# A change to a kernel

A Trainium2 kernel in Tile. Each change is traced through the code before it is run; then its result is given, and at the end why.

## The inputs

From the reference program:

~~~python
kernel_name = 'mk_sandwich_d1_jaxref_r2_48c96b'
~~~

The reference program's inputs, by name, type and shape:

~~~text
L0_attn_r: float32 [8, 2048, 512]
L0_attn_B_re: float32 [64]
L0_attn_B_im: float32 [64]
L0_attn_C_re: float32 [512, 64]
L0_attn_C_im: float32 [512, 64]
L0_attn_P_re: float32 [64]
L0_attn_P_im: float32 [64]
L0_attn_Q_re: float32 [64]
L0_attn_Q_im: float32 [64]
L0_attn_diag_re: float32 [64]
L0_attn_diag_im: float32 [64]
L0_attn_step: float32 [1]
L0_attn_D: float32 [1]
L0_ffn_wf: float32 [512, 512]
L0_ffn_uf: float32 [512, 512]
L0_ffn_bf: float32 [512]
L0_ffn_wi: float32 [512, 512]
L0_ffn_ui: float32 [512, 512]
L0_ffn_bi: float32 [512]
L0_ffn_wc: float32 [512, 512]
L0_ffn_uc: float32 [512, 512]
L0_ffn_bc: float32 [512]
L0_ffn_wo: float32 [512, 512]
L0_ffn_uo: float32 [512, 512]
L0_ffn_bo: float32 [512]
L0_ffn_in_c: float32 [512]
~~~

## The kernel

This version passes the check below. Parts that the changes do not touch are left out, as marked.

~~~python
import math
from contextlib import ExitStack
import numpy as np
import concourse.bass as bass
import concourse.tile as tile
from concourse import mybir
from concourse._compat import with_exitstack
F16 = mybir.dt.float16
F32 = mybir.dt.float32
I32 = mybir.dt.int32
AF = mybir.ActivationFunctionType
ALU = mybir.AluOpType
AX = mybir.AxisListType
PSUM = bass.MemoryType.PSUM
DRAM = bass.MemoryType.DRAM
P = 128
L = 2048
H = 512
NB = 8
NS = 64
NJ = L // P
G = 32
NG = H // G
GB = G * NB
HS = 16
EPS = 1e-5
SC = 32.0
SW = 64.0
# ... lines 29 to 34 stand in the diff
def s4_gated_block(ctx, tc, a, dbg=None):
    nc = tc.nc
    V, S, T, Q = nc.vector, nc.scalar, nc.tensor, nc.gpsimd
    dma = nc.sync.dma_start
    const = ctx.enter_context(tc.tile_pool(name="const", bufs=1))
    dram = ctx.enter_context(tc.tile_pool(name="dram", bufs=1, space=DRAM))
    kpad = dram.tile([2, H // HS, 2 * P, HS], F16, name="kpad")
    y_d = dram.tile([NJ, P, H // HS, NB, HS], F32, name="y_d")
    x1_d = dram.tile([NJ, P, NB, H], F32, name="x1_d")
    cst = const.tile([P, 2 * P + 3 * NJ + 2], F32, name="cst")
    dma(out=cst, in_=a["consts"])
    ident = cst[:, 0:P]
    jmat = cst[:, P : 2 * P]
    ccos = cst[:, 2 * P : 2 * P + NJ]
    csin = cst[:, 2 * P + NJ : 2 * P + 2 * NJ]
    cnco = cst[:, 2 * P + 2 * NJ : 2 * P + 3 * NJ]
    sg = cst[:, 2 * P + 3 * NJ : 2 * P + 3 * NJ + 1]
    nsg = cst[:, 2 * P + 3 * NJ + 1 : 2 * P + 3 * NJ + 2]
    kctx = ExitStack()
    kp = kctx.enter_context(tc.tile_pool(name="kp", bufs=1))
    pcol = kp.tile([P, 10], F32, name="pcol")
    dma(out=pcol, in_=a["pcol"])
    def col(i):
        return pcol[:, i : i + 1]
    at16 = kp.tile([P, 2, P], F16, name="at16")
    bm16 = kp.tile([P, 2, P], F16, name="bm16")
    aps = kp.tile([P, LEV + 1, 2, P], F16, name="aps")
    ch16 = kp.tile([P, 2, H], F16, name="ch16")
    unsc = const.tile([P, 1], F32, name="unsc")
    def split(hi, lo, src):
# ... lines 65 to 71 stand in the diff
    ectx, mctx, rctx, pctx = ExitStack(), ExitStack(), ExitStack(), ExitStack()
    ce = ectx.enter_context(tc.tile_pool(name="ce", bufs=1))
    cm = mctx.enter_context(tc.tile_pool(name="cm", bufs=1))
# ... lines 75 to 100 stand in the diff
        lim = lamb[:, None, NS:].to_broadcast([P, NQ, NS])
        nco = cnco[:, :, None].to_broadcast([P, NQ, NS])
        sth = sp.tile([P, NQ], F32, name="sth")
        V.tensor_scalar(sth, csin, rhs_, None, ALU.mult)
        dre, dim = dri[:, 0], dri[:, 1]
        V.tensor_tensor(dim, nco, lim, ALU.mult)
        Q.tensor_tensor(dre, nco, lre, ALU.mult)
# ... lines 108 to 120 stand in the diff
        for i, (x1, x2) in enumerate(((B1, B2), (P1, P2))):
            V.tensor_scalar(sb2, col(x2), col(QIM), sg, ALU.mult, ALU.mult)
# ... lines 123 to 178 stand in the diff
        av = sp.tile([2, 2, NS], F32, name="av")
        tav = sp.tile([2, 2, NS], F32, name="tav")
        V.tensor_scalar(tav[:, 0, :], dgp[:, 1, :], s1i[:, 1, :], None, ALU.mult)
# ... lines 182 to 193 stand in the diff
        dge = sp.tile([P, 2, 1], F32, name="dge")
# ... lines 195 to 317 stand in the diff
        wpool[n] = ctx.enter_context(tc.tile_pool(name=f"fw{n}", bufs=bufs, side="right", reuse_waits="tile"))
    def weight_load(w, k, n):
        wls[w, k] = wpool[n].tile([P, 2, H], F32, name="wl")
        d = dma(out=wls[w, k], in_=a["wt"][w, k : k + 2].rearrange("k p m -> p k m"))
        if w in WORDER[6:]:
            tc.keep_in_program_order(d)
    def weight_split(w, k, n):
        if w not in wts:
            i = WORDER.index(w)
            wts[w] = wpool[0 if i < 2 else 1 if i < 6 else 3].tile([P, 2, KT, H], F16, name=f"w{w}", bufs=1)
        hi, lo, wl = wts[w][:, 0, k : k + 2], wts[w][:, 1, k : k + 2], wls.pop((w, k))
        S.activation(hi, wl, AF.Copy, scale=SW)
        V.scalar_tensor_tensor(lo, wl, SW, hi, ALU.mult, ALU.subtract)
    def mm3(out, w, x, start=True, stop=True):
# ... lines 332 to 337 stand in the diff
            yrow[q, cj, tp] = FE.tile([P, H // HS, 2, HS], F32, name=f"y{cj}", bufs=1)
# ... lines 339 to 386 stand in the diff
                xg = cr.tile([P, JQ, NB, G], F32, name="xg")
                dma(out=xg, in_=a["xr"][jq * JQ : (jq + 1) * JQ, :, g].rearrange("j p b h -> p j b h"))
                xgs[g, jq] = xg
        def norm_x(g, jp, part):
            if g not in us or not 0 <= jp < NJ // JP:
                return
            j0 = jp * JP
            js = slice(j0, j0 + JP)
            u, xg = us[g], xgs[g, j0 // JQ][:, j0 % JQ : j0 % JQ + JP]
            x3, xv = xg.rearrange("p j b h -> p (j b) h"), xg.rearrange("p j b h -> p j h b")
            bc = lambda m: m[:, js, :].rearrange("p j b -> p (j b)")[:, :, None].to_broadcast([P, JP * NB, G])
            if part == 0:
                Q.tensor_tensor(x3, x3, bc(mu1), ALU.subtract)
            elif part == 1:
                V.tensor_tensor(x3, x3, bc(rs1), ALU.mult)
            elif part == 2:
                S.activation(u[:, js, 0], xv, AF.Copy)
            else:
                Q.tensor_tensor(u[:, js, 1], xv, u[:, js, 0], ALU.subtract)
        def chain_in(g, j):
            if j == 0:
                xs_[g] = (ce, cb)[g % 2].tile([P, NJ - 1, 2, GB], F16, name="x", bufs=1)
            u = us[g].rearrange("p j i h b -> p j i (h b)")
            pxs[g, j] = px.tile([P, GB], F32, name="pxt")
            mm3(pxs[g, j], lambda i: bm16[:, i, :], lambda i: u[:, j, i, :], stop=(j == 0))
        def chain_step(g, j):
            x, pxt = xs_[g], pxs.pop((g, j))
            if j:
                mm3(pxt, lambda i: at16[:, i, :], lambda i: x[:, j - 1, i, :], start=False)
            split(x[:, j, 0, :], x[:, j, 1, :], pxt)
# ... lines 417 to 423 stand in the diff
                m = cb.tile([P, 2, P, HS], F16, name="m", bufs=4)
                Q.tensor_copy(m[:, :, 0:4, :], mb[:, :, :, sl * HS : (sl + 1) * HS])
                ms[sl] = m
        def tap_step(sl, lv, k):
            m, n = ms[sl], 1 << lv
            kw = min(n, 512 // HS)
            pmt = pm_.tile([P, 512], F32, name="pmt")
            pv = pmt[:, 0 : kw * HS]
            mm3(pv, lambda i: aps[:, lv, i, :], lambda i: m[:, i, k : k + kw, :].rearrange("p k h -> p (k h)"))
            split(m[:, 0, n + k : n + k + kw, :].rearrange("p k h -> p (k h)"),
                  m[:, 1, n + k : n + k + kw, :].rearrange("p k h -> p (k h)"), pv)
        def tap_steps(g):
            steps = [(lv, k) for lv in range(2, LEV) for k in range(0, 1 << lv, min(1 << lv, 512 // HS))]
            return [(sl, lv, k) for lv, k in steps for sl in (2 * g, 2 * g + 1)]
        def conv_mm(g, c):
            u, x = us[g], xs_[g]
            if c % 2 == 0:
                pys[g] = py.tile([P, 4, NJ * NB], F32, name="pyt")
            for hg in (2 * c, 2 * c + 1):
                sl, hm = 2 * g + hg // HS, hg % HS
                t0, m = t0s[sl], ms[sl]
                o = pys[g][:, hg % 4, :]
                mm3(o, lambda i: t0[:, i, :, hm], lambda i: u[:, :, i, hg, :], stop=False)
                mm3(o[:, NB:], lambda i: m[:, i, :, hm], lambda i: x[:, :, i, hg * NB : (hg + 1) * NB], start=False)
        def conv_out(g, c4):
            h4 = c4 * 4 % HS
            if h4 == 0:
                ys[g] = cb.tile([P, NJ * NB, HS], F32, name="y")
            y = ys[g]
            S.activation(y[:, :, h4 : h4 + 4].rearrange("p c h -> p h c"), pys[g], AF.Gelu, scale=unsc)
            if h4 == HS - 4:
                sl = (g * G + c4 * 4) // HS
                dma(out=y_d[:, :, sl].rearrange("j p b h -> p j (b h)"), in_=y.rearrange("p (j b) h -> p j (b h)", b=NB))
        def conv_last(g):
            u, x, JH = us[g], xs_[g], NJ // 2
            yt = {}
            for j0 in (0, JH):
                for sl in (2 * g, 2 * g + 1):
                    t0, m = t0s[sl], ms[sl]
                    if j0 == 0:
                        yt[sl] = cb.tile([P, 2, JH * NB, HS], F32, name="y")
                    y = yt[sl][:, j0 // JH]
                    for h8 in range(0, HS, 8):
                        pyt = py.tile([P, 8, JH * NB], F32, name="pyt")
                        for hm in range(h8, h8 + 8):
                            hg = sl % 2 * HS + hm
                            o, c = pyt[:, hm - h8], NB if j0 == 0 else 0
                            mm3(o, lambda i: t0[:, i, :, hm], lambda i: u[:, j0 : j0 + JH, i, hg, :], stop=False)
                            mm3(o[:, c:], lambda i: m[:, i, :, hm],
                                lambda i: x[:, max(j0 - 1, 0) : j0 + JH - 1, i, hg * NB : (hg + 1) * NB], start=False)
                        S.activation(y[:, :, h8 : h8 + 8].rearrange("p c h -> p h c"), pyt, AF.Gelu, scale=unsc)
                    d = dma(out=y_d[j0 : j0 + JH, :, sl].rearrange("j p b h -> p j (b h)"), in_=y.rearrange("p (j b) h -> p j (b h)", b=NB))
                if j0 == 0:
                    with tc.issue_after(d.ins):
# ... lines 478 to 500 stand in the diff
        wjobs = {
            1: {4 * i: (wa[i - 1 : i] if i else [], wa[i : i + 1]) for i in range(4)},
            2: {1: (wa[3:], [])},
            NG - 2: {i + i // 2: ([], wb[i : i + 1]) for i in range(8)},
        }
        for i in range(8):
# ... lines 507 to 513 stand in the diff
                rctx.close()
                open_weights(1, 1)
            if not nxt:
                ectx.close()
                FR = ctx.enter_context(tc.tile_pool(name="fr", bufs=1, side="right", reuse_waits="tile"))
                fcol = FR.tile([P, 4, KT], F32, name="fcol")
                dma(out=fcol, in_=a["fcol"])
                bo = FR.tile([P, H], F32, name="bo")
                dma(out=bo, in_=a["bo"])
                for cj in range(2):
                    yload(0, cj, 0, slice(2 * g - 2, 2 * g))
            with tc.manual_schedule(engines=MAN):
                if ahead:
                    load_taps(g + 1)
                    if g == NG - 2:
                        mctx.close()
                        FE = ctx.enter_context(tc.tile_pool(name="fe", bufs=1, side="right", reuse_waits="tile"))
                        for cj in range(2):
                            yload(0, cj, 0, slice(0, 2 * g))
                    taps = tap_steps(g + 1)
                    chain_in(g + 1, 0)
                if nn:
                    load_x(g + 2)
                if not nxt:
                    conv_last(g)
                    continue
                for s_ in range(NJ):
                    if ahead and s_ < NJ - 1:
                        chain_step(g + 1, s_)
                    if s_ % 2 == 0 and s_:
                        conv_out(g, s_ // 2 - 1)
                    conv_mm(g, s_)
                    if ahead and 1 <= s_ <= 12:
                        tap_step(*taps[s_ - 1])
                    if ahead and s_ < NJ - 2:
                        chain_in(g + 1, s_ + 1)
                    k = s_ // 2
                    if nn:
                        for part, lag in ((0, 0), (2, 1)) if s_ % 2 == 0 else ((1, 0), (3, 1)):
                            norm_x(g + 2, k - lag, part)
                        if s_ == NJ - 1:
                            norm_x(g + 2, k, 2)
                            norm_x(g + 2, k, 3)
# ... lines 557 to 561 left out
                conv_out(g, NJ // 2 - 1)
    kctx.close()
    FT = ctx.enter_context(tc.tile_pool(name="ft", bufs=2, reuse_waits="tile"))
    FW2 = wpool[3] = ctx.enter_context(tc.tile_pool(name="fw3", bufs=1, reuse_waits="tile"))
    pz = ctx.enter_context(tc.tile_pool(name="pz", bufs=1, space=PSUM, reuse_waits="tile"))
    pg = ctx.enter_context(tc.tile_pool(name="pg", bufs=3, space=PSUM, reuse_waits="tile"))
    def lnstat(src, tag):
        n = len(src)
        st = FT.tile([P, n, 6], F32, name="st" + tag)
        mv = FT.tile([P, n, 2], F32, name="mv" + tag, bufs=4)
        for i, v in enumerate(src):
            V.bn_stats(st[:, i], v)
        for i in range(n):
            V.bn_aggr(mv[:, i], st[:, i])
        rs = FT.tile([P, n], F32, name="rs" + tag, bufs=4)
        V.tensor_scalar(rs, mv[:, :, 1], EPS, None, ALU.add)
        Q.tensor_tensor(rs, rs, nhalf[:, 0:n], ALU.pow)
        return [(mv[:, i, 0:1], rs[:, i : i + 1]) for i in range(n)]
    x1s, xts, xns, c16, cst_ = {}, {}, {}, {}, {}
    NQB = NJ // 2
    BP = 2 * P
    def prep(q, t, cjs=(0, 1)):
# ... lines 584 to 586 left out
        xv, yv = {}, {}
        for cj in cjs:
            r = FR.tile([P, H], F32, name=f"xr{cj}")
            dma(out=r, in_=a["r"][t, (2 * q + cj) * P : (2 * q + cj + 1) * P])
            xv[cj] = r.rearrange("p (g h) -> p g h", h=HS)
            yv[cj] = yrow[q, cj, t // 2][:, :, t % 2]
        for cj, (mu, rs) in zip(cjs, lnstat(yv.values(), "y")):
            x1 = x1s[q, t, cj] = FT.tile([P, H], F32, name="x1", bufs=4)
            x1v = x1.rearrange("p (g h) -> p g h", h=HS)
            V.tensor_scalar(x1v, yv[cj], mu, rs, ALU.subtract, ALU.mult)
# ... lines 597 to 603 left out
    def turn(q, t, cjs=(0, 1)):
# ... lines 605 to 607 left out
        for cj in cjs:
            xn = xns.pop((q, t, cj))
            pt = pz.tile([P, KT, P], F32, name="pt", tag="pz" if (q, cj) == (0, 1) else "pt")
            for k in range(KT):
                T.transpose(pt[:, k], xn[:, k * P : (k + 1) * P], ident)
            cs = slice(cj * P, (cj + 1) * P)
            split(xt[:, 0, :, cs], xt[:, 1, :, cs], pt)
    def scan(q, t, mr=range(KT)):
        xt = xts[q, t]
        for m in mr:
            ms = slice(m * P, (m + 1) * P)
# ... lines 619 to 628 left out
            bs = bias if t else bias0
# ... lines 630 to 650 left out
    def last(q):
        for cj in range(2):
            cs = slice(cj * P, (cj + 1) * P)
# ... lines 654 to 659 left out
    def head(q, t):
        hv = []
        for cj in range(2):
            cs = slice(cj * P, (cj + 1) * P)
# ... lines 664 to 679 left out
    bias = FR.tile([P, 3, KT], F32, name="bias")
# ... lines 681 to 688 left out
    with tc.manual_schedule(engines=MAN):
# ... lines 690 to 784 left out
~~~

## The check

Each version is built for the chip and then run in the instruction-level simulator with its race detector on. The run must end, and the outputs must be finite and agree with the reference within bounds. A version can fail by a data race, a semaphore race, a deadlock, NaN or inf, wrong values, a read of memory that it has not written, or a refusal by the build. The simulator fills memory that was never written with NaN and refuses most reads of bytes that still belong to an earlier tile. Tile gives a tile its slot at its first write; tiles of one tag take their slots in the order in which the code first writes them, while other ready work may be reordered; a deadlock over slots is found when the kernel is built.

## Change 1, to the kernel above

~~~diff
--- before.py
+++ after.py
@@ -29,6 +29,7 @@
 LEV = 7
 TCKW = dict(schedule_with_timeline_sim=True)
 KT = H // P
+NP1 = 2
 ND = (2, 2, 3, 3, 3, 3) + (5, 5) * 5
 QRE, QIM, B1, B2, P1, P2, LRE, LIM, STEP, DD = range(10)
 @with_exitstack
@@ -65,7 +66,6 @@
         S.activation(hi, src, AF.Copy)
         V.tensor_tensor(lo, src, hi, ALU.subtract)
     nhalf = const.tile([P, NB], F32, name="nhalf")
-    V.memset(nhalf, -0.5)
     mu1 = kp.tile([P, NJ, NB], F32, name="mu1")
     rs1 = kp.tile([P, NJ, NB], F32, name="rs1")
     cb = kctx.enter_context(tc.tile_pool(name="cb", bufs=2))
@@ -75,26 +75,45 @@
     cr = rctx.enter_context(tc.tile_pool(name="cr", bufs=2))
     xp = pctx.enter_context(tc.tile_pool(name="xs", bufs=2, side="right"))
     pm_ = kctx.enter_context(tc.tile_pool(name="pm", bufs=2, space=PSUM))
-    with ExitStack() as sctx:
-        sp = sctx.enter_context(tc.tile_pool(name="setup", bufs=1, side="right"))
-        ps = sctx.enter_context(tc.tile_pool(name="setup_ps", bufs=2, space=PSUM))
-        lamb = sp.tile([P, 2 * NS], F32, name="lamb")
-        dma(out=lamb, in_=a["lamb"])
-        prow = sp.tile([2, 3, 2, NS], F32, name="prow")
-        dma(out=prow, in_=a["prow"])
-        sg2 = sp.tile([2, 2], F32, name="sg2")
-        dma(out=sg2, in_=a["sg2"])
-        NQ = NJ
-        dri = cb.tile([P, 2, NQ, NS], F32, name="dri", tag="m", bufs=4)
-        ck = cb.tile([P, 3, H], F32, name="ck", tag="t0", bufs=3)
-        craw, cs, kk = ck[:, 0], ck[:, 1], ck[:, 2]
-        khz = cb.tile([P, 3, H], F16, name="khz", tag="t0", bufs=3)
-        kh, zz = khz[:, 0:2], khz[:, 2]
-        nc.scalar.dma_start(out=craw, in_=a["ct"])
-        stc = sp.tile([P, 1], F32, name="stc")
-        V.tensor_scalar(stc, col(STEP), 1e-6, None, ALU.max)
-        hs = sp.tile([P, 1], F32, name="hs")
-        V.tensor_scalar(hs, stc, 0.5, None, ALU.mult)
+    sctx = ExitStack()
+    sp = sctx.enter_context(tc.tile_pool(name="setup", bufs=1, side="right"))
+    ps = sctx.enter_context(tc.tile_pool(name="setup_ps", bufs=2, space=PSUM))
+    lamb = sp.tile([P, 2 * NS], F32, name="lamb")
+    dma(out=lamb, in_=a["lamb"])
+    prow = sp.tile([2, 3, 2, NS], F32, name="prow")
+    dma(out=prow, in_=a["prow"])
+    sg2 = sp.tile([2, 2], F32, name="sg2")
+    dma(out=sg2, in_=a["sg2"])
+    NQ = NJ
+    dri = cb.tile([P, 2, NQ, NS], F32, name="dri", tag="m", bufs=4)
+    ck = cb.tile([P, 3, H], F32, name="ck", tag="t0", bufs=3)
+    craw, cs, kk = ck[:, 0], ck[:, 1], ck[:, 2]
+    kh = cb.tile([P, 2, H], F16, name="kh", tag="t0", bufs=3)
+    sq16 = cb.tile([P, 16, P], F32, name="sq16", tag="t0", bufs=3)
+    vv = sq16[:, LEV + 1]
+    stc = sp.tile([P, 1], F32, name="stc")
+    hs = sp.tile([P, 1], F32, name="hs")
+    hneg = sp.tile([P, 1], F32, name="hneg")
+    mx = sp.tile([P, 2], F32, name="mx")
+    def cinv(out, z, n, tag):
+        w = z.shape[-1]
+        sq = sp.tile([n, 2, w], F32, name="sq" + tag)
+        V.tensor_tensor(sq, z, z, ALU.mult)
+        den = sp.tile([n, w], F32, name="den" + tag)
+        V.tensor_tensor(den, sq[:, 0, :], sq[:, 1, :], ALU.add)
+        V.reciprocal(den, den)
+        V.tensor_tensor(out[:, 0, :], z[:, 0, :], den, ALU.mult)
+        V.scalar_tensor_tensor(out[:, 1, :], z[:, 1, :], -1.0, den, ALU.mult, ALU.mult)
+    def cmul(out, x, y, n, tag):
+        w = x.shape[-1]
+        t1 = sp.tile([n, 2, w], F32, name="t1" + tag, tag=f"t1_{n}_{w}")
+        t2 = sp.tile([n, 2, w], F32, name="t2" + tag, tag=f"t2_{n}_{w}")
+        V.tensor_tensor(t1, x, y, ALU.mult)
+        V.tensor_tensor(out[:, 0, :], t1[:, 0, :], t1[:, 1, :], ALU.subtract)
+        V.tensor_tensor(t2[:, 0, :], x[:, 0, :], y[:, 1, :], ALU.mult)
+        V.tensor_tensor(t2[:, 1, :], x[:, 1, :], y[:, 0, :], ALU.mult)
+        V.tensor_tensor(out[:, 1, :], t2[:, 0, :], t2[:, 1, :], ALU.add)
+    def spectral():
         rhs_ = sp.tile([P, 1], F32, name="rhs_")
         V.reciprocal(rhs_, hs)
         lre = lamb[:, None, 0:NS].to_broadcast([P, NQ, NS])
@@ -108,13 +127,8 @@
         V.tensor_tensor(dim, dim, sth[:, :, None].to_broadcast([P, NQ, NS]), ALU.add)
         dss = cb.tile([P, 2, NQ, NS], F32, name="dss", tag="m", bufs=4)
         dsq, dsr = dss[:, 0], dss[:, 1]
+        S.activation(dsr, dre, AF.Square)
         S.activation(dsq, dim, AF.Square)
-        S.activation(dsr, dre, AF.Square)
-        V.tensor_tensor(dsq, dsq, dsr, ALU.add)
-        V.reciprocal(dsq, dsq)
-        dcat = cb.tile([P, NQ, 2, NS], F32, name="dcat", tag="m", bufs=4)
-        Q.tensor_tensor(dcat[:, :, 0, :], dre, dsq, ALU.mult)
-        V.tensor_tensor(dcat[:, :, 1, :], dim, dsq, ALU.mult)
         wc = sp.tile([P, 4], F32, name="wc")
         tw = sp.tile([P, 1], F32, name="tw")
         sb2 = sp.tile([P, 1], F32, name="sb2")
@@ -123,56 +137,99 @@
             V.scalar_tensor_tensor(wc[:, 2 * i : 2 * i + 1], col(x1), col(QRE), sb2, ALU.mult, ALU.add)
             V.tensor_scalar(tw, col(x2), col(QRE), nsg, ALU.mult, ALU.mult)
             V.scalar_tensor_tensor(wc[:, 2 * i + 1 : 2 * i + 2], col(x1), col(QIM), tw, ALU.mult, ALU.add)
+        yield
+        V.tensor_tensor(dsq, dsq, dsr, ALU.add)
+        V.reciprocal(dsq, dsq)
+        dcat = cb.tile([P, NQ, 2, NS], F32, name="dcat", tag="m", bufs=4)
+        Q.tensor_tensor(dcat[:, :, 0, :], dre, dsq, ALU.mult)
+        V.tensor_tensor(dcat[:, :, 1, :], dim, dsq, ALU.mult)
+        yield
         dT = cb.tile([P, NQ, P], F32, name="dT", tag="m", bufs=4)
         for q in range(0, NQ, 4):
             ptr = ps.tile([P, 4, P], F32, name="ptr")
             for i in range(4):
                 T.transpose(ptr[:, i, :], dcat[:, q + i].rearrange("p c n -> p (c n)"), ident)
+            yield
             (S.copy if q % 8 else V.tensor_copy)(dT[:, q : q + 4, :], ptr)
         pk = ps.tile([P, NQ, 4], F32, name="pk", tag="ptr")
         for q in range(NQ):
             T.matmul(pk[:, q, :], lhsT=dT[:, q, :], rhs=wc, start=True, stop=True)
+        e2i = sp.tile([P, 2, NQ], F32, name="e2i")
+        V.tensor_copy(e2i, cst[:, 2 * P : 2 * P + 2 * NJ].rearrange("p (c q) -> p c q", c=2))
+        r8 = sp.tile([P, NQ, 8], F32, name="r8")
+        V.tensor_copy(r8[:, :, 0:2].rearrange("p q c -> p c q"), e2i)
+        V.tensor_copy(r8[:, :, 4], csin)
+        V.tensor_copy(r8[:, :, 5], cnco)
+        cf = sp.tile([P, 4], F32, name="cf")
+        V.tensor_scalar(cf[:, 0:1], col(B1), 1.0 / L, None, ALU.mult)
+        V.tensor_scalar(cf[:, 1:2], col(B2), sg, 1.0 / L, ALU.mult, ALU.mult)
+        V.tensor_scalar(cf[:, 2:3], col(P1), -1.0 / L, None, ALU.mult)
+        V.tensor_scalar(cf[:, 3:4], col(P2), nsg, 1.0 / L, ALU.mult, ALU.mult)
+        for _ in range(5):
+            yield
+        kc = sp.tile([P, NQ, 4], F32, name="kc")
+        V.tensor_tensor(kc, pk, ccos[:, :, None].to_broadcast([P, NQ, 4]), ALU.mult)
+        yield
+        kd = sp.tile([P, 2, NQ], F32, name="kd")
+        V.tensor_scalar(kd[:, 0, :], kc[:, :, 2], 1.0, None, ALU.add)
+        V.tensor_copy(kd[:, 1, :], kc[:, :, 3])
+        kn = sp.tile([P, 2, NQ], F32, name="kn")
+        V.tensor_copy(kn, kc[:, :, 0:2].rearrange("p q c -> p c q"))
+        ki = sp.tile([P, 2, NQ], F32, name="ki")
+        cinv(ki, kd, P, "h")
+        yield
+        kap = sp.tile([P, 2, NQ], F32, name="kap")
+        cmul(kap, kn, ki, P, "i")
+        yield
+        ek = sp.tile([P, 2, NQ], F32, name="ek")
+        cmul(ek, kap, e2i, P, "j")
+        yield
+        V.tensor_copy(r8[:, :, 2:4].rearrange("p q c -> p c q"), ek)
+        V.tensor_copy(r8[:, :, 6], ek[:, 1, :])
+        V.tensor_scalar(r8[:, :, 7], ek[:, 0, :], -1.0, None, ALU.mult)
+        psum_s = ps.tile([8, 2 * NS], F32, name="psum_s", tag="ptr")
+        for q in range(NQ):
+            T.matmul(psum_s, lhsT=r8[:, q, :], rhs=dcat[:, q].rearrange("p c n -> p (c n)"), start=(q == 0), stop=(q == NQ - 1))
+        for _ in range(3):
+            yield
+        s8 = sp.tile([8, 2, 2, NS], F32, name="s8")
+        V.tensor_copy(s8, psum_s.rearrange("p (c n) -> p c n", c=2)[:, :, None, :].to_broadcast([8, 2, 2, NS]))
+        psw = ps.tile([P, P], F32, name="psw", tag="ptr")
+        for c in range(2):
+            T.matmul(psw[:, 0:4], lhsT=s8[:, c].rearrange("p d n -> p (d n)"), rhs=ident[0:8, 4 * c : 4 * c + 4], start=(c == 0), stop=(c == 1))
+        yield
+        wprod = sp.tile([P, 4], F32, name="wprod")
+        V.tensor_tensor(wprod, psw[:, 0:4], cf, ALU.mult)
+        V.tensor_reduce(vv[:, 0:1], wprod, AX.X, ALU.add)
+    atrs = []
+    def et(name):
+        return sp.tile([P, P], F32, name=name, bufs=2)
+    def powers():
         pq = sp.tile([2, 2, 2, NS], F32, name="pq")
         V.tensor_scalar(pq[:, 0, 0, :], prow[:, 0, 0, :], sg2[:, 0:1], None, ALU.mult)
         V.tensor_scalar(pq[:, 1, 1, :], prow[:, 1, 1, :], sg2[:, 0:1], None, ALU.mult)
         V.tensor_copy(pq[:, 0, 1, :], prow[:, 0, 1, :])
         V.tensor_copy(pq[:, 1, 0, :], prow[:, 1, 0, :])
         one_m = sp.tile([2, 2, NS], F32, name="one_m")
-        hneg = sp.tile([P, 1], F32, name="hneg")
-        V.tensor_scalar(hneg, hs, -1.0, None, ALU.mult)
         V.tensor_scalar(one_m[:, 0, :], prow[:, 2, 0, :], hneg[0:2], 1.0, ALU.mult, ALU.add)
         V.tensor_scalar(one_m[:, 1, :], prow[:, 2, 1, :], hneg[0:2], None, ALU.mult)
-        def cinv(out, z, n, tag):
-            w = z.shape[-1]
-            sq = sp.tile([n, 2, w], F32, name="sq" + tag)
-            V.tensor_tensor(sq, z, z, ALU.mult)
-            den = sp.tile([n, w], F32, name="den" + tag)
-            V.tensor_tensor(den, sq[:, 0, :], sq[:, 1, :], ALU.add)
-            V.reciprocal(den, den)
-            V.tensor_tensor(out[:, 0, :], z[:, 0, :], den, ALU.mult)
-            V.scalar_tensor_tensor(out[:, 1, :], z[:, 1, :], -1.0, den, ALU.mult, ALU.mult)
-        def cmul(out, x, y, n, tag):
-            w = x.shape[-1]
-            t1 = sp.tile([n, 2, w], F32, name="t1" + tag, tag=f"t1_{n}_{w}")
-            t2 = sp.tile([n, 2, w], F32, name="t2" + tag, tag=f"t2_{n}_{w}")
-            V.tensor_tensor(t1, x, y, ALU.mult)
-            V.tensor_tensor(out[:, 0, :], t1[:, 0, :], t1[:, 1, :], ALU.subtract)
-            V.tensor_tensor(t2[:, 0, :], x[:, 0, :], y[:, 1, :], ALU.mult)
-            V.tensor_tensor(t2[:, 1, :], x[:, 1, :], y[:, 0, :], ALU.mult)
-            V.tensor_tensor(out[:, 1, :], t2[:, 0, :], t2[:, 1, :], ALU.add)
         dgr = sp.tile([2, 2, NS], F32, name="dgr")
         cinv(dgr, one_m, 2, "a")
+        yield
         dgp = sp.tile([2, 2, NS], F32, name="dgp")
         cmul(dgp, dgr, pq[:, 0], 2, "b")
-        bv = sp.tile([2, 2, NS], F32, name="bv")
-        cmul(bv, dgr, pq[:, 1], 2, "c")
         qdp = sp.tile([2, 2, NS], F32, name="qdp")
         cmul(qdp, dgp, pq[:, 1], 2, "d")
+        yield
         ssum = sp.tile([2, 2, 1], F32, name="ssum")
         V.tensor_reduce(ssum, qdp, AX.X, ALU.add)
         s1 = sp.tile([2, 2, 1], F32, name="s1")
         V.tensor_scalar(s1[:, 0, :], ssum[:, 0, :], hs[0:2], 1.0, ALU.mult, ALU.add)
         V.tensor_scalar(s1[:, 1, :], ssum[:, 1, :], hs[0:2], None, ALU.mult)
+        bv = sp.tile([2, 2, NS], F32, name="bv")
+        cmul(bv, dgr, pq[:, 1], 2, "c")
+        V.tensor_scalar(bv[:, 1, :], bv[:, 1, :], -1.0, None, ALU.mult)
+        yield
         s1i = sp.tile([2, 2, 1], F32, name="s1i")
         cinv(s1i, s1, 2, "e")
         V.tensor_scalar(s1i, s1i, stc[0:2], -1.0, ALU.mult, ALU.mult)
@@ -182,12 +239,16 @@
         V.tensor_scalar(tav[:, 1, :], dgp[:, 0, :], s1i[:, 1, :], None, ALU.mult)
         V.scalar_tensor_tensor(av[:, 0, :], dgp[:, 0, :], s1i[:, 0, :], tav[:, 0, :], ALU.mult, ALU.subtract)
         V.scalar_tensor_tensor(av[:, 1, :], dgp[:, 1, :], s1i[:, 0, :], tav[:, 1, :], ALU.mult, ALU.add)
-        V.tensor_scalar(bv[:, 1, :], bv[:, 1, :], -1.0, None, ALU.mult)
+        pe = ps.tile([P, P], F32, name="pe")
+        T.matmul(pe, lhsT=av.rearrange("p c n -> p (c n)"), rhs=bv.rearrange("p c n -> p (c n)"), start=True, stop=True)
+        pt = ps.tile([P, P], F32, name="pt")
+        T.matmul(pt, lhsT=bv.rearrange("p c n -> p (c n)"), rhs=av.rearrange("p c n -> p (c n)"), start=True, stop=True)
         omc = sp.tile([P, 2, 1], F32, name="omc")
         V.tensor_scalar(omc[:, 0, :], col(LRE), hneg, 1.0, ALU.mult, ALU.add)
         V.tensor_scalar(omc[:, 1, :], col(LIM), hneg, None, ALU.mult)
         dgc = sp.tile([P, 2, 1], F32, name="dgc")
         cinv(dgc, omc, P, "f")
+        yield
         lc = sp.tile([P, 2, 1], F32, name="lc")
         V.tensor_scalar(lc[:, 0, :], col(LRE), stc, None, ALU.mult)
         V.tensor_scalar(lc[:, 1, :], col(LIM), stc, None, ALU.mult)
@@ -195,123 +256,80 @@
         cmul(dge, dgc, lc, P, "g")
         ndge = sp.tile([P, 1], F32, name="ndge")
         V.tensor_scalar(ndge, dge[:, 1, :], -1.0, None, ALU.mult)
-        def et(name):
-            return sp.tile([P, P], F32, name=name, bufs=2)
-        sq16 = cb.tile([P, 16, P], F32, name="sq16", tag="t0", bufs=3)
+        yield
         e, etr, atr = et("e"), et("etr"), sq16[:, 0]
-        atrs = [atr]
-        pe = ps.tile([P, P], F32, name="pe")
-        T.matmul(pe, lhsT=av.rearrange("p c n -> p (c n)"), rhs=bv.rearrange("p c n -> p (c n)"), start=True, stop=True)
-        pt = ps.tile([P, P], F32, name="pt")
-        T.matmul(pt, lhsT=bv.rearrange("p c n -> p (c n)"), rhs=av.rearrange("p c n -> p (c n)"), start=True, stop=True)
         V.scalar_tensor_tensor(e, ident, dge[:, 0, :], pe, ALU.mult, ALU.add)
         V.scalar_tensor_tensor(e, jmat, dge[:, 1, :], e, ALU.mult, ALU.add)
         V.scalar_tensor_tensor(etr, ident, dge[:, 0, :], pt, ALU.mult, ALU.add)
         V.scalar_tensor_tensor(etr, jmat, ndge, etr, ALU.mult, ALU.add)
         V.tensor_tensor(atr, etr, ident, ALU.add)
+        atrs.append(atr)
+        low = []
         def keep_a(lv, e):
-            af = et("af")
+            af = sp.tile([P, P], F32, name="af", bufs=3)
             Q.tensor_tensor(af, e, ident, ALU.add)
-            split(aps[:, lv, 0, :], aps[:, lv, 1, :], af)
-        keep_a(0, e)
+            S.activation(aps[:, lv, 0, :], af, AF.Copy)
+            low.append((aps[:, lv, 1, :], af, aps[:, lv, 0, :]))
         for lv in range(1, LEV + 1):
             pe = ps.tile([P, P], F32, name="pe")
             T.matmul(pe, lhsT=atr, rhs=e, start=True, stop=True)
             pt = ps.tile([P, P], F32, name="pt")
             T.matmul(pt, lhsT=e, rhs=atr, start=True, stop=True)
+            keep_a(lv - 1, e)
+            yield
+            if len(low) > 1:
+                V.tensor_tensor(*low.pop(0), ALU.subtract)
             e2, etr2, atr2 = et("e"), et("etr"), sq16[:, lv]
-            V.tensor_tensor(e2, pe, e, ALU.add)
             V.tensor_tensor(etr2, pt, etr, ALU.add)
             V.tensor_tensor(atr2, etr2, ident, ALU.add)
+            V.tensor_tensor(e2, pe, e, ALU.add)
             e, etr, atr = e2, etr2, atr2
             atrs.append(atr)
-            keep_a(lv, e)
-        split(at16[:, 0, :], at16[:, 1, :], atr)
-        kc = sp.tile([P, NQ, 4], F32, name="kc")
-        V.tensor_tensor(kc, pk, ccos[:, :, None].to_broadcast([P, NQ, 4]), ALU.mult)
-        kd = sp.tile([P, 2, NQ], F32, name="kd")
-        V.tensor_scalar(kd[:, 0, :], kc[:, :, 2], 1.0, None, ALU.add)
-        V.tensor_copy(kd[:, 1, :], kc[:, :, 3])
-        kn = sp.tile([P, 2, NQ], F32, name="kn")
-        V.tensor_copy(kn, kc[:, :, 0:2].rearrange("p q c -> p c q"))
-        ki = sp.tile([P, 2, NQ], F32, name="ki")
-        cinv(ki, kd, P, "h")
-        kap = sp.tile([P, 2, NQ], F32, name="kap")
-        cmul(kap, kn, ki, P, "i")
-        e2i = sp.tile([P, 2, NQ], F32, name="e2i")
-        V.tensor_copy(e2i, cst[:, 2 * P : 2 * P + 2 * NJ].rearrange("p (c q) -> p c q", c=2))
-        ek = sp.tile([P, 2, NQ], F32, name="ek")
-        cmul(ek, kap, e2i, P, "j")
-        r8 = sp.tile([P, NQ, 8], F32, name="r8")
-        V.tensor_copy(r8[:, :, 0:2].rearrange("p q c -> p c q"), e2i)
-        V.tensor_copy(r8[:, :, 2:4].rearrange("p q c -> p c q"), ek)
-        V.tensor_copy(r8[:, :, 4], csin)
-        V.tensor_copy(r8[:, :, 5], cnco)
-        V.tensor_copy(r8[:, :, 6], ek[:, 1, :])
-        V.tensor_scalar(r8[:, :, 7], ek[:, 0, :], -1.0, None, ALU.mult)
-        psum_s = ps.tile([8, 2 * NS], F32, name="psum_s", tag="ptr")
-        for q in range(NQ):
-            T.matmul(psum_s, lhsT=r8[:, q, :], rhs=dcat[:, q].rearrange("p c n -> p (c n)"), start=(q == 0), stop=(q == NQ - 1))
-        s8 = sp.tile([8, 2, 2, NS], F32, name="s8")
-        V.tensor_copy(s8, psum_s.rearrange("p (c n) -> p c n", c=2)[:, :, None, :].to_broadcast([8, 2, 2, NS]))
-        psw = ps.tile([P, P], F32, name="pt")
-        for c in range(2):
-            T.matmul(psw[:, 0:4], lhsT=s8[:, c].rearrange("p d n -> p (d n)"), rhs=ident[0:8, 4 * c : 4 * c + 4], start=(c == 0), stop=(c == 1))
-        cf = sp.tile([P, 4], F32, name="cf")
-        V.tensor_scalar(cf[:, 0:1], col(B1), 1.0 / L, None, ALU.mult)
-        V.tensor_scalar(cf[:, 1:2], col(B2), sg, 1.0 / L, ALU.mult, ALU.mult)
-        V.tensor_scalar(cf[:, 2:3], col(P1), -1.0 / L, None, ALU.mult)
-        V.tensor_scalar(cf[:, 3:4], col(P2), nsg, 1.0 / L, ALU.mult, ALU.mult)
-        wprod = sp.tile([P, 4], F32, name="wprod")
-        V.tensor_tensor(wprod, psw[:, 0:4], cf, ALU.mult)
-        vv = sq16[:, LEV + 1]
-        V.tensor_reduce(vv[:, 0:1], wprod, AX.X, ALU.add)
+        keep_a(LEV, e)
+        S.activation(at16[:, 0, :], atr, AF.Copy)
+        yield
+        low.append((at16[:, 1, :], atr, at16[:, 0, :]))
+        for x in low:
+            V.tensor_tensor(*x, ALU.subtract)
+    def finish():
         for lv in range(LEV):
             n = 1 << lv
-            pv = ps.tile([P, P], F32, name="pe")
+            pv = ps.tile([P, P], F32, name="pv", tag="pe")
             T.matmul(pv[:, 0:n], lhsT=atrs[lv], rhs=vv[:, 0:n], start=True, stop=True)
+            yield
             V.tensor_copy(vv[:, n : 2 * n], pv[:, 0:n])
-        mx = sp.tile([P, 2], F32, name="mx")
         V.tensor_reduce(mx[:, 0:1], vv, AX.X, ALU.max, apply_absolute_value=True)
-        V.tensor_scalar(mx[:, 1:2], col(DD), -1.0, None, ALU.mult)
-        V.tensor_tensor(mx[:, 1:2], mx[:, 1:2], col(DD), ALU.max)
-        V.tensor_scalar(mx[:, 1:2], mx[:, 1:2], SC / 16384.0, None, ALU.mult)
         mxx = sp.tile([P, 1], F32, name="mxx")
-        V.tensor_tensor(mxx, mx[:, 0:1], mx[:, 1:2], ALU.max)
-        V.tensor_scalar(mxx, mxx, 1e-30, None, ALU.max)
-        pm = ps.tile([P, P], F32, name="pt")
+        V.tensor_scalar(mxx, mx[:, 0:1], mx[:, 1:2], 1e-30, ALU.max, ALU.max)
+        pm = ps.tile([P, P], F32, name="pmx", tag="pt")
         T.transpose(pm[0:1, :], mxx, ident)
-        mrow = sp.tile([1, P], F32, name="mrow")
-        V.tensor_reduce(mrow[:, 0:1], pm[0:1, :], AX.X, ALU.max)
-        orow = sp.tile([1, P], F32, name="orow")
-        V.memset(orow, 1.0)
-        pm2 = ps.tile([P, P], F32, name="pe")
-        T.matmul(pm2[:, 0:1], lhsT=orow, rhs=mrow[:, 0:1], start=True, stop=True)
+        pb = ps.tile([P, P], F32, name="pb", tag="pt")
+        T.transpose(pb, vv, ident)
+        pkk = ps.tile([P, H], F32, name="pkk", tag="ptr")
+        T.matmul(pkk, lhsT=vv, rhs=cs, start=True, stop=True)
+        yield
+        mrow = sp.tile([1, 1], F32, name="mrow")
+        V.tensor_reduce(mrow, pm[0:1, :], AX.X, ALU.max)
+        pm2 = ps.tile([P, P], F32, name="pm2", tag="pe")
+        T.matmul(pm2[:, 0:1], lhsT=orow, rhs=mrow, start=True, stop=True)
+        yield
         mall = sp.tile([P, 1], F32, name="mall")
-        V.tensor_copy(mall, pm2[:, 0:1])
-        V.tensor_scalar(mall.bitcast(I32), mall.bitcast(I32), 0x7F800000, None, ALU.bitwise_and)
+        V.tensor_scalar(mall.bitcast(I32), pm2[:, 0:1].bitcast(I32), 0x7F800000, None, ALU.bitwise_and)
         svi = sp.tile([P, 1], I32, name="svi")
         V.tensor_scalar(svi, mall.bitcast(I32), -1.0, float(253 << 23), ALU.mult, ALU.add)
         sv = svi.bitcast(F32)
+        S.activation(bm16[:, 0, :], pb, AF.Copy, scale=sv)
         V.tensor_scalar(unsc, mall, 2.0 / SC, None, ALU.mult)
-        vs = sq16[:, LEV + 2]
-        V.tensor_scalar(vs, vv, sv, None, ALU.mult)
-        pb = ps.tile([P, P], F32, name="pt")
-        T.transpose(pb, vs, ident)
-        split(bm16[:, 0, :], bm16[:, 1, :], pb)
-        V.tensor_scalar(cs, craw, nsg, SC, ALU.mult, ALU.mult)
-        split(ch16[:, 0, :], ch16[:, 1, :], cs)
-        pkk = ps.tile([P, H], F32, name="ptr")
-        T.matmul(pkk, lhsT=vs, rhs=cs, start=True, stop=True)
-        V.tensor_copy(kk, pkk)
         dsc = sp.tile([P, 1], F32, name="dsc")
         V.tensor_scalar(dsc, col(DD), sv, SC, ALU.mult, ALU.mult)
+        V.tensor_scalar(kk, pkk, sv, None, ALU.mult)
         V.tensor_scalar(kk[0:1, :], kk[0:1, :], dsc[0:1], None, ALU.add)
-        split(kh[:, 0, :], kh[:, 1, :], kk)
-        V.memset(zz, 0.0)
+        S.activation(kh[:, 0, :], kk, AF.Copy)
+        V.scalar_tensor_tensor(bm16[:, 1, :], pb, sv, bm16[:, 0, :], ALU.mult, ALU.subtract)
+        yield
+        V.tensor_tensor(kh[:, 1, :], kk, kh[:, 0, :], ALU.subtract)
         for hl in range(2):
-            dma(out=kpad[hl, :, 0 : P - 1].rearrange("g t h -> t g h"), in_=zz[0 : P - 1].rearrange("p (g h) -> p g h", h=HS))
-            dma(out=kpad[hl, :, P - 1 : 2 * P - 1].rearrange("g t h -> t g h"), in_=kh[:, hl, :].rearrange("p (g h) -> p g h", h=HS))
+            dma(out=kpad[hl, :, P : 2 * P].rearrange("g t h -> t g h"), in_=kh[:, hl, :].rearrange("p (g h) -> p g h", h=HS))
     WORDER = (0, 1, 2, 4, 5, 6, 3, 7)
     wts, wls, wpool = {}, {}, {}
     def open_weights(n, bufs):
@@ -332,6 +350,65 @@
         T.matmul(out, lhsT=w(0), rhs=x(0), start=start, stop=False)
         T.matmul(out, lhsT=w(1), rhs=x(0), start=False, stop=False)
         T.matmul(out, lhsT=w(0), rhs=x(1), start=False, stop=stop)
+    def stats(j):
+        HB, nd = NB // 2, ND[j]
+        na = NB - nd
+        mv = xp.tile([P, NB, 2], F32, name="mv")
+        sm = xp.tile([P, 3, NB], F32, name="sm")
+        ve = xp.tile([P, NB], F32, name="ve")
+        st = xp.tile([P, NB, 6], F32, name="st")
+        xh = []
+        for i in range(2):
+            tag = ("y", "xg", "y", "xg", "u2")[(2 * j + i) % 5]
+            xh.append({"y": cb, "xg": cr, "u2": ce}[tag].tile([P, NG, HB, G], F32, name="xs", tag=tag, bufs=1 if tag == "u2" else 2))
+            dma(out=xh[i], in_=a["xr"][j, :, :, i * HB : (i + 1) * HB])
+        row = lambda b: xh[b // HB][:, :, b % HB, :]
+        dv = [b for b in range(NB) if (b < nd // 2) or (HB <= b < HB + nd - nd // 2)]
+        dv = list(range(nd))
+        ac = [b for b in range(NB) if b not in dv]
+        def junk():
+            return xp.tile([P, NG, G], F16, name="jk", bufs=1)
+        acts = [lambda i=i, b=b: S.activation(junk(), row(b), AF.Copy, accum_out=sm[:, 0, i : i + 1]) for i, b in enumerate(ac)]
+        acts.append(lambda: S.mul(sm[:, 1, 0:na], sm[:, 0, 0:na], -1.0 / H))
+        acts += [lambda i=i, b=b: S.activation(junk(), row(b), AF.Square, bias=sm[:, 1, i : i + 1], accum_out=sm[:, 2, i : i + 1]) for i, b in enumerate(ac)]
+        n = max(nd, 4)
+        for k in range(n):
+            if k < nd:
+                V.bn_stats(st[:, k, :], row(dv[k]))
+            for f in acts[len(acts) * k // n : len(acts) * (k + 1) // n]:
+                f()
+            yield
+        for k in range(nd):
+            V.bn_aggr(mv[:, k, :], st[:, k, :])
+        Q.tensor_scalar(ve[:, 0:nd], mv[:, 0:nd, 1], EPS, None, ALU.add)
+        Q.tensor_scalar(ve[:, nd:], sm[:, 2, 0:na], 1.0 / H, EPS, ALU.mult, ALU.add)
+        Q.tensor_copy(mu1[:, j, 0:nd], mv[:, 0:nd, 0])
+        Q.tensor_scalar(mu1[:, j, nd:], sm[:, 1, 0:na], -1.0, None, ALU.mult)
+        xc = xp.tile([P, 2, NB, G], F32, name="xc")
+        for i in range(2):
+            bs = slice(i * HB, (i + 1) * HB)
+            Q.tensor_tensor(xc[:, :, bs], xh[i][:, 0:2], mu1[:, None, j, bs, None].to_broadcast([P, 2, HB, G]), ALU.subtract)
+        Q.tensor_tensor(rs1[:, j, :], ve, nhalf, ALU.pow)
+        def rest():
+            V.tensor_tensor(xc, xc, rs1[:, None, j, :, None].to_broadcast([P, 2, NB, G]), ALU.mult)
+            for g in range(2):
+                xv = xc[:, g].rearrange("p b h -> p h b")
+                S.activation(us[g][:, j, 0], xv, AF.Copy)
+                Q.tensor_tensor(us[g][:, j, 1], xv, us[g][:, j, 0], ALU.subtract)
+        pend.append(rest)
+    pend = []
+    done = [0]
+    def fill_gen():
+        for j in range(NJ):
+            g = stats(j)
+            for i, _ in enumerate(g):
+                if i == 2 and pend:
+                    pend.pop(0)()
+                    done[0] = j
+                yield
+        yield
+        pend.pop(0)()
+        done[0] = NJ
     yrow = {}
     def yload(q, cj, tp, sl=slice(0, H // HS)):
         if (q, cj, tp) not in yrow:
@@ -339,48 +416,41 @@
         dma(out=yrow[q, cj, tp][:, sl], in_=y_d[2 * q + cj, :, sl, 2 * tp : 2 * tp + 2])
     JQ = 8
     JP = 2
+    us, xs_, ms, t0s, xgs, pxs, pys, ys = ({} for _ in range(8))
+    for g in range(2):
+        us[g] = (cb, cr, ce)[g % 3].tile([P, NJ, 2, G, NB], F16, name="u", tag=f"u{g % 3}", bufs=1)
     MAN = {mybir.EngineType.PE, mybir.EngineType.Activation, mybir.EngineType.DVE, mybir.EngineType.Pool}
+    fill = fill_gen()
+    zz = sp.tile([H // HS, P * HS], F16, name="zz")
+    orow = sp.tile([1, P], F32, name="orow")
+    with tc.manual_schedule(engines=MAN):
+        V.memset(nhalf, -0.5)
+        V.memset(orow, 1.0)
+        Q.memset(zz, 0.0)
+        V.tensor_scalar(stc, col(STEP), 1e-6, None, ALU.max)
+        V.tensor_scalar(hs, stc, 0.5, None, ALU.mult)
+        V.tensor_scalar(hneg, hs, -1.0, None, ALU.mult)
+        gens = [spectral(), powers()]
+        n = 0
+        while gens:
+            gens = [g for g in gens if next(g, g) is not g]
+            n += 1
+            if n == 1:
+                for hl in range(2):
+                    dma(out=kpad[hl, :, 0:P].rearrange("g t h -> g (t h)"), in_=zz)
+                V.tensor_scalar(cs, craw, nsg, SC, ALU.mult, ALU.mult)
+                S.activation(ch16[:, 0, :], cs, AF.Copy)
+                V.tensor_scalar(mx[:, 1:2], col(DD), -1.0, None, ALU.mult)
+                V.tensor_scalar(mx[:, 1:2], mx[:, 1:2], col(DD), SC / 16384.0, ALU.max, ALU.mult)
+            if n == 2:
+                V.tensor_tensor(ch16[:, 1, :], cs, ch16[:, 0, :], ALU.subtract)
+            next(fill, None)
+        for _ in finish():
+            next(fill, None)
+    sctx.close()
     with ExitStack() as cctx:
         px = cctx.enter_context(tc.tile_pool(name="px", bufs=3, space=PSUM, reuse_waits="tile"))
         py = cctx.enter_context(tc.tile_pool(name="py", bufs=3, space=PSUM, reuse_waits="tile"))
-        us, xs_, ms, t0s, xgs, pxs, pys, ys = ({} for _ in range(8))
-        def stats(j):
-            HB, nd = NB // 2, ND[j]
-            mv = xp.tile([P, NB, 2], F32, name="mv")
-            sm = xp.tile([P, 3, NB], F32, name="sm")
-            ve = xp.tile([P, NB], F32, name="ve")
-            st = xp.tile([P, NB, 6], F32, name="st")
-            xh = []
-            for i in range(2):
-                tag = ("y", "xg", "y", "xg", "u2")[(2 * j + i) % 5]
-                xh.append((cr if tag == "xg" else ce if tag == "u2" else cb).tile([P, NG, HB, G], F32, name="xs", tag=tag, bufs=1 if tag == "u2" else 2))
-                dma(out=xh[i], in_=a["xr"][j, :, :, i * HB : (i + 1) * HB])
-            row = lambda b: xh[b // HB][:, :, b % HB, :]
-            for b in range(nd):
-                V.bn_stats(st[:, b, :], row(b))
-                V.bn_aggr(mv[:, b, :], st[:, b, :])
-            na = NB - nd
-            for b in range(na):
-                jk = xp.tile([P, NG, G], F16, name="jk", bufs=1)
-                S.activation(jk, row(nd + b), AF.Copy, accum_out=sm[:, 0, b : b + 1])
-            S.mul(sm[:, 1, 0:na], sm[:, 0, 0:na], -1.0 / H)
-            for b in range(na):
-                jk = xp.tile([P, NG, G], F16, name="jk", bufs=1)
-                S.activation(jk, row(nd + b), AF.Square, bias=sm[:, 1, b : b + 1], accum_out=sm[:, 2, b : b + 1])
-            Q.tensor_scalar(ve[:, 0:nd], mv[:, 0:nd, 1], EPS, None, ALU.add)
-            Q.tensor_scalar(ve[:, nd:], sm[:, 2, 0:na], 1.0 / H, EPS, ALU.mult, ALU.add)
-            Q.tensor_tensor(rs1[:, j, :], ve, nhalf, ALU.pow)
-            Q.tensor_copy(mu1[:, j, 0:nd], mv[:, 0:nd, 0])
-            Q.tensor_scalar(mu1[:, j, nd:], sm[:, 1, 0:na], -1.0, None, ALU.mult)
-            xc = xp.tile([P, 2, NB, G], F32, name="xc")
-            for i in range(2):
-                bs = slice(i * HB, (i + 1) * HB)
-                Q.tensor_tensor(xc[:, :, bs], xh[i][:, 0:2], mu1[:, None, j, bs, None].to_broadcast([P, 2, HB, G]), ALU.subtract)
-            V.tensor_tensor(xc, xc, rs1[:, None, j, :, None].to_broadcast([P, 2, NB, G]), ALU.mult)
-            for g in range(2):
-                xv = xc[:, g].rearrange("p b h -> p h b")
-                S.activation(us[g][:, j, 0], xv, AF.Copy)
-                Q.tensor_tensor(us[g][:, j, 1], xv, us[g][:, j, 0], ALU.subtract)
         def load_x(g):
             us[g] = (cb, cr, ce)[g % 3].tile([P, NJ, 2, G, NB], F16, name="u", tag=f"u{g % 3}", bufs=1)
             for jq in range(NJ // JQ):
@@ -417,7 +487,7 @@
         def load_taps(g):
             for sl in (2 * g, 2 * g + 1):
                 t0 = cb.tile([P, 2, P, HS], F16, name="t0", bufs=3)
-                base = kpad[:, sl, 0:P, :]
+                base = kpad[:, sl, 1 : P + 1, :]
                 tap = bass.AP(base.tensor, base.offset, [[HS, P], [2 * P * H, 2], [1, P * HS]])
                 dma(out=t0.rearrange("p i t h -> p i (t h)"), in_=tap)
                 t0s[sl] = t0
@@ -478,23 +548,44 @@
                         for cj in range(2):
                             yload(0, cj, 0, slice(2 * g, 2 * g + 2))
         mb = cm.tile([P, 2, 4, H], F16, name="mb")
-        for k in range(4):
-            pmt = pm_.tile([P, 512], F32, name="pmt")
-            lv, src = ((0, None), (0, 0), (1, 0), (1, 1))[k]
-            mm3(pmt, lambda i: aps[:, lv, i, :], lambda i: ch16[:, i, :] if src is None else mb[:, i, src, :])
-            split(mb[:, 0, k, :], mb[:, 1, k, :], pmt)
-        for g in range(2):
-            us[g] = (cb, cr, ce)[g % 3].tile([P, NJ, 2, G, NB], F16, name="u", tag=f"u{g % 3}", bufs=1)
-        for j in range(NJ):
-            stats(j)
-            for g in range(2):
-                if j < NJ - 1:
-                    chain_in(g, j)
-                    chain_step(g, j)
-        for g in range(2):
-            load_taps(g)
-            for st_ in tap_steps(g):
-                tap_step(*st_)
+        def chain_lo(g, j):
+            x, pxt = xs_[g], pxs.pop((g, j))
+            V.tensor_tensor(x[:, j, 1, :], pxt, x[:, j, 0, :], ALU.subtract)
+        def chain_hi(g, j):
+            x, pxt = xs_[g], pxs[g, j]
+            if j:
+                mm3(pxt, lambda i: at16[:, i, :], lambda i: x[:, j - 1, i, :], start=False)
+            S.activation(x[:, j, 0, :], pxt, AF.Copy)
+        with tc.manual_schedule(engines=MAN):
+            for k in range(4):
+                pmt = pm_.tile([P, 512], F32, name="pmt")
+                lv, src = ((0, None), (0, 0), (1, 0), (1, 1))[k]
+                mm3(pmt, lambda i: aps[:, lv, i, :], lambda i: ch16[:, i, :] if src is None else mb[:, i, src, :])
+                S.activation(mb[:, 0, k, :], pmt, AF.Copy)
+                next(fill, None)
+                V.tensor_tensor(mb[:, 1, k, :], pmt, mb[:, 0, k, :], ALU.subtract)
+            taps = []
+            for g in range(NP1):
+                load_taps(g)
+                taps += tap_steps(g)
+            todo = [(g, j) for j in range(NJ - 1) for g in range(NP1)]
+            for g in range(NP1):
+                chain_in(g, 0)
+            live = True
+            while todo or live or taps:
+                now = []
+                while todo and len(now) < NP1 and done[0] > min(todo[0][1] + 1, NJ - 1):
+                    now.append(todo.pop(0))
+                for gj in now:
+                    chain_hi(*gj)
+                if taps:
+                    tap_step(*taps.pop(0))
+                live = next(fill, 0) is None
+                for g, j in now:
+                    chain_lo(g, j)
+                    if j < NJ - 2:
+                        chain_in(g, j + 1)
+                live = next(fill, 0) is None
         pctx.close()
         wa = [(w, k, 0) for w in WORDER[:2] for k in (0, 2)]
         wb = [(w, k, i % 2) for i, (w, k) in enumerate((w, k) for w in WORDER[2:6] for k in (0, 2))]
@@ -507,7 +598,7 @@
             wjobs[NG - 2].setdefault(i + i // 2 + 3, ([], []))[0].append(wb[i])
         for g in range(NG):
             nxt, nn = g + 1 < NG, g < NG - 2
-            ahead = g > 0 and nxt
+            ahead = g >= NP1 - 1 and nxt
             if g == 1:
                 open_weights(0, 1)
             if g == NG - 2:
~~~

### Trace

**Step 1. The diff, hunk by hunk.**
- Constant `NP1 = 2`.
- `V.memset(nhalf, -0.5)` moves from the top into the manual block.
- Setup head: the `with ExitStack() as sctx` block becomes an explicit `sctx`. `ck`, `kh` and `sq16` share tag `t0` (bufs=3), and `stc`, `hs`, `hneg`, `mx` are only declared. `khz` and the line `nc.scalar.dma_start(out=craw, in_=a["ct"])` are removed.
- `spectral`, `powers` and `finish` become generators. Setup PSUM tags are `ptr`, `pe`, `pt`, two slots each.
- The `kpad` write moves from offset `P - 1` to `P`, with zeros in `0:P`.
- `stats`, `fill_gen`, `pend` and `done` are new forms, and `us` is created earlier.
- A manual driver interleaves the generators with `fill`, then `sctx.close()`.
- `load_taps` base becomes `1 : P + 1`.
- The first chains and taps are interleaved under `NP1`; `ahead` becomes `g >= NP1 - 1`.

**Step 2. `nhalf` and the small scalars.** Does a reader come before `V.memset(nhalf, -0.5)`? `nhalf` is read in `stats` by `Q.tensor_tensor(rs1[:, j, :], ve, nhalf, ALU.pow)`. `stats` runs only through `next(fill, None)` and `next(fill, 0)`, all issued after the memset at the head of the manual block. `stc`, `hs` and `hneg` are written in the three following lines, before either generator starts. `orow` is memset there as well. These close.

**Step 3. The `kpad` offset.** Before, data began at row 127 and the tap base was row 0. Now data begins at row 128 and the base is row 1. For partition 0, t=0 the row read is 1, a zero; for p+t=127 the row is 128, the first tap; for p=127, t=127 the row is 255, the last written. The write of zeros covers rows 0 to 127: `zz` is `[32, 2048]` F16, matching `kpad[hl, :, 0:P]` as g by (t h) = 32 by 128·16. `Q.memset(zz, 0.0)` precedes it. All rows read, 1 to 255, are written.

**Step 4. PSUM slots.** `pm_` holds two banks, and `ptr`, `pe`, `pt` hold two each: eight in all. Tag `ptr` is used by four `ptr` tiles, then `pk`, `psum_s`, `psw`, `pkk`. `pk` is last read by `kc`, placed before the `psum_s` matmuls. With two slots, `psw` needs `pk`'s slot, freed by `kc`; `pkk` needs `psum_s`'s slot, freed by the `s8` copy, which is printed earlier. After `sctx.close()`, `px` and `py` take three each beside `pm_`, eight again. No wait cycle shows here.

**Step 5. Rings in `powers`.** Can `af` (bufs=3) run dry? At lv=1, `keep_a(0, e)` appends one entry and nothing is popped. At lv=2 there are two entries and one is popped. At lv=7 the same, leaving one; `keep_a(LEV, e)` makes two, plus the `at16` entry, which uses no `af`. At most two are alive when a third is written. `e` and `etr` alternate over two slots, and level lv-2's tiles are last read by matmuls and `keep_a` issued before level lv's write. This holds.

**Step 6. Tag `t0`, and who writes each part.** Three tiles on three slots, so no slot wait among them. `sq16[:, lv]` for lv 0 to 7 is written by `powers`; `vv` column 0 by the `tensor_reduce` of `wprod`; columns 1 to 127 by the seven doublings in `finish` (n = 1, 2, ..., 64, filling n to 2n). `kh` is written by `S.activation(kh[:, 0, :], ...)` and the subtract. Of `ck`, `kk` is written from `pkk` in `finish`, and `cs` in the driver. That leaves `craw = ck[:, 0]`.

**Step 7. Who writes `craw`?** Its only reader is in the driver at n == 1: `V.tensor_scalar(cs, craw, nsg, SC, ALU.mult, ALU.mult)`. In the old code its writer was the scalar-queue DMA from `a["ct"]`, a removed line. Could it reappear elsewhere? The new setup head goes `vv = sq16[:, LEV + 1]`, `stc`, `hs`, `hneg`, `mx`, `def cinv`, with no DMA of `a["ct"]`. The hunk header gives 45 new lines: six context lines and 39 added, and 39 added lines are printed, so none is hidden. The unchanged lines between that hunk and the next (`lim`, `nco`, `sth`, `dre, dim`) do not write it. The input DMAs issued up to the read load `cst`, `pcol`, `lamb`, `prow` and `sg2`, besides the zero store to `kpad`; none fills `craw`. The omitted lines start at 557, long after this reader.

On the first trip of `while gens`, `n` becomes 1 and the read is issued. `ck` has at this point received no write at all: its first write is the same instruction's output, `cs = ck[:, 1]`. So 128 by 512 fp32 of `ck[:, 0]` are read with no writer. The bytes are either never-written NaN fill or left from another owner of that memory.

**Step 8. Is the value used?** `S.activation(ch16[:, 0, :], cs, AF.Copy)`, the subtract into `ch16[:, 1, :]`, and `T.matmul(pkk, lhsT=vv, rhs=cs, ...)` all use it; `kk`, `kpad` and `mb` follow. The read is unconditional and feeds every output.

**Step 9. The remaining places.** `done[0] = j` is set after the deferred `rest` of row j-1, so rows up to j-1 of `us` are in place. The loop's test `done[0] > min(todo[0][1] + 1, NJ - 1)` for j=0 needs done ≥ 2, so row 1 is ready for `chain_in(g, 1)`; for j=7 it needs 9, row 8 ready; for j=14 it needs 16, reached at the last line of `fill_gen`. `px` has three slots and two live tiles, each popped in `chain_lo` before the next `chain_in` of that g.

`xc`: at most one `rest` is pending when the next is built, since it is popped at i == 2 and each row yields at least four times.

`V.tensor_scalar(mall.bitcast(I32), pm2[:, 0:1].bitcast(I32), ...)` has one PSUM input on VectorE, a placement the Trainium skill's PSUM page permits. `ahead` at g=0 is now `0 >= 1`, false, as `g > 0` gave. Scaling after the transpose uses `sv`, equal on all partitions because `pm2` broadcasts one maximum through `orow`, so the algebra is kept.

**Step 10. Weighing.** The one fault found is certain on every schedule: `cs` is computed from `ck[:, 0]`, whose sole writer was deleted with the setup block. It is met on the first trip of the driver loop, ahead of any NaN that would reach an output. Because it is a read of unwritten tile bytes, a read refusal is expected first; a NaN report is the runner-up, and a builder refusal of a tile read before its first write is less likely.

Verdict before the run: it reads memory that it has not written, or goes out of bounds (chance of passing: 3 in 100).

### Result

The version was refused by the build.

~~~text
ValueError: Not enough space for pool "setup" with 20.1875 kb per partition, max_allocated=0 in MemoryType.SB. There was 18.75 kb per partition left
  Pool allocated at kernel.py:79
  line 873, in kernel: s4_gated_block(tc, a)
~~~

## Trying a fix

The build stops at pool "setup" (`sp`): it asks for 20.1875 kb per partition and 18.75 kb are left. Recounting its tags, each padded to 32 bytes, gives 20672 bytes, exactly 20.1875 kb. The new `zz = sp.tile([H // HS, P * HS], ...)` takes 4096 of them; the zeros formerly lay in `khz` under tag `t0`. The third `af` slot adds 512. At least 1472 bytes must go. Halving `zz` and storing it twice per `hl` frees 2048, giving 18.1875 kb, and keeps the contiguous zero rows and the three-slot ring. Behind the refusal, step 7's fault remains: the deleted `a["ct"]` load leaves `craw` unwritten before `cs` reads it, so that load returns.

~~~diff
--- before.py
+++ after.py
@@ -89,4 +89,5 @@
     ck = cb.tile([P, 3, H], F32, name="ck", tag="t0", bufs=3)
     craw, cs, kk = ck[:, 0], ck[:, 1], ck[:, 2]
+    nc.scalar.dma_start(out=craw, in_=a["ct"])
     kh = cb.tile([P, 2, H], F16, name="kh", tag="t0", bufs=3)
     sq16 = cb.tile([P, 16, P], F32, name="sq16", tag="t0", bufs=3)
@@ -422,5 +423,5 @@
     MAN = {mybir.EngineType.PE, mybir.EngineType.Activation, mybir.EngineType.DVE, mybir.EngineType.Pool}
     fill = fill_gen()
-    zz = sp.tile([H // HS, P * HS], F16, name="zz")
+    zz = sp.tile([H // HS, P // 2 * HS], F16, name="zz")
     orow = sp.tile([1, P], F32, name="orow")
     with tc.manual_schedule(engines=MAN):
@@ -438,5 +439,6 @@
             if n == 1:
                 for hl in range(2):
-                    dma(out=kpad[hl, :, 0:P].rearrange("g t h -> g (t h)"), in_=zz)
+                    for t0 in (0, P // 2):
+                        dma(out=kpad[hl, :, t0 : t0 + P // 2].rearrange("g t h -> g (t h)"), in_=zz)
                 V.tensor_scalar(cs, craw, nsg, SC, ALU.mult, ALU.mult)
                 S.activation(ch16[:, 0, :], cs, AF.Copy)
~~~

The setup pool falls to 18624 bytes against 19200 left. Four stores, each 32 rows of 1024 elements, cover `kpad` rows 0 to 127 for both halves, and `cs` now has a written source. The restored load adds no tile. What remains is risk hidden by the early refusal: slot order among the interleaved generators, or the fourth `t0` tap load, which must wait for the first convolution while later `xr` loads proceed. No such fault is found in the printed code, so a pass is favoured. Chance of passing: 77 in 100.

The patched version passed the check.

The pass confirms that the smaller `setup` pool fits and that the rest builds and runs; the patched version was not run on a chip. The patch cures the fault for the check. It gives up one 4 KiB-per-row store per `hl` for two of half that, and keeps the interleaving and the `af` ring. The restored `craw` load was not tested alone. The third `af` buffer is another place to save, but its 512 bytes alone would not suffice.

## Why change 1 failed

The deciding rule is that a pool must fit in what is left of each partition. The rule comes from the message, the sizes from the code. The allocator reserves a tile's row on every partition, so `zz` costs its full row although it uses only 32. Before the change the pool took 16,544 bytes and fitted; a narrower `mrow` now gives back 480. The restored `craw` load plays no part in the space refusal.

On a chip. The build refuses this version, so no program exists and nothing reaches a chip.

The trace in hindsight. No step summed the SBUF pool. Step 3 wrote that `zz` is `[32, 2048]` F16 but checked only its shape against `kpad`, not its bytes per partition. Steps 4 and 6 counted PSUM banks and `t0` slots only.

The space was predictable within a small margin. The printed tiles of `const`, `kp`, `cb`, `ce`, `cm`, `cr` and `xs` come to 193,632 bytes. Out of roughly 208 KiB (212,992), the usable size that the Trainium skill's SBUF page gives, that leaves about 19,360, already too little for `setup`.

Steps 7 and 8 are right that `craw` lost its only writer. The patched version restores that load, so it lacks the fault; what the fault would have reported was not run. Step 10's ranking of that read as the first failure was false: the pool refusal came ahead of it. Step 5 misnames the last readers of `e` and `etr`: in code order they are the `V.tensor_tensor` lines that write `e2` and `etr2`, also issued before level lv's write, so its conclusion stands.

To carry over. When a change moves a buffer out of a shared tag into a new tile, add up the pool in bytes per partition and compare the sum with what the other open pools leave. A tile on few partitions still costs its whole row length on all 128.
